# A change to a kernel

A Trainium2 kernel in raw Bass. Each change is traced through the code before it is run; then its result is given, and at the end why.

## The inputs

From the reference program:

~~~python
kernel_name = 'mk_gnn_preln_d4_gnn_r64_228c9c'
~~~

The reference program's inputs, by name, type and shape:

~~~text
x: float32 [100000, 64]
src: int32 [25000]
dst: int32 [25000]
edge_attr_64: float32 [25000, 64]
L0_gnn_memory_weights: float32 [64]
L0_gnn_gru_w_ih: float32 [192, 64]
L0_gnn_gru_w_hh: float32 [192, 64]
L0_gnn_gru_b_ih: float32 [192]
L0_gnn_gru_b_hh: float32 [192]
L0_gnn_wt_w: float32 [4096, 64]
L0_gnn_wt_b: float32 [4096]
L0_gnn_gcn_bias: float32 [64]
L1_gnn_W1: float32 [64, 128]
L1_gnn_b1: float32 [128]
L1_gnn_W2: float32 [128, 64]
L1_gnn_b2: float32 [64]
L2_gnn_W_self: float32 [64, 64]
L2_gnn_W_neigh: float32 [64, 64]
L2_gnn_bias: float32 [64]
L3_gnn_W_att: float32 [4, 64, 64]
L3_gnn_a_src: float32 [4, 64]
L3_gnn_a_dst: float32 [4, 64]
L3_gnn_W_g: float32 [64, 64]
L3_gnn_b_g: float32 [64]
L3_gnn_W_w: float32 [128, 64]
L3_gnn_b_w: float32 [64]
~~~

## The kernel

This version passes the check below. Parts that the changes do not touch are left out, as marked.

~~~python
import numpy as np
import concourse.bass as bass
from concourse import mybir
F32 = mybir.dt.float32
I32 = mybir.dt.int32
ALU = mybir.AluOpType
ACT = mybir.ActivationFunctionType
AX = mybir.AxisListType
N, E, D = 100000, 25000, 64
P = 125
T = E // P
G = 5
GC = T // G
UC = 8
GU = GC // UC
HALF = GC // 2
# ... lines 17 to 19 left out
DU = DC // UC
HC, HU = DC // 2, DU // 2
LONE = 5
DENSE_STAGES = (1,)
RK = 4
HEADS = 4
# ... lines 26 to 30 left out
_NORM, _MOMENTS = 8, 7
def _turn(dense=False, **edge):
    chunk = {"dl": 32, "ds0": 32, "ds1": 32, "df": 1, "dr": 2, "std": 3, "o": 2 * DU,
             "dve": 2 * _NORM + _MOMENTS + 2} if dense else {}
    return {k: edge.get(k, 0) + chunk.get(k, 0) for k in {**edge, **chunk}}
TURN = {
    "rows": _turn(True, gx=16 * HALF, hc=1, std=1, o=GU, dve=_NORM),
# ... lines 38 to 44 stand in the diff
BY_BUFFER = {"xl0": 32, "xl1": 32}
DST_TURN = [
    _turn(True, gd=16 * HALF, xu=1, o=GU, dve=_NORM + 3, std=1),
    {**BY_BUFFER, "xu": 1, "o": GU},
    {**BY_BUFFER, "zl": 32, "xu": 1, "o": GU},
    {"dve": 1, "xu": 1},
    {**BY_BUFFER, "xu": 1, "o": GU, "dve": 1},
]
class Seen:
    def __init__(self):
        self.n, self.g, self.per, self.start = {name: 1 for name in COUNT_FROM_ONE}, None, {}, {}
    def add(self, name, k=1):
        self.n[name] = self.n.get(name, 0) + k
        return self.value(name)
# ... lines 59 to 61 left out
    def by_pairs(self, engine, per, body):
        with engine.Fori(0, G // 2) as k:
            self.enter(k, {name: v if name in ("xl0", "xl1") else 2 * v for name, v in per.items()})
            body(k * 2, 0)
            body(k * 2 + 1, 1)
            self.leave(G // 2)
# ... lines 68 to 70 left out
    def leave(self, turns):
        got = {k: v - self.start.get(k, 0) for k, v in self.n.items() if v != self.start.get(k, 0)}
        assert got == {k: v for k, v in self.per.items() if v}, (got, self.per)
        for k, v in got.items():
            self.n[k] += v * (turns - 1)
        self.g, self.per = None, {}
COUNT_FROM_ONE = ("o", "zu", "am", "hc", "df", "dr", "xu", "ds1")
def gnn_kernel(nc, a, out):
# ... lines 79 to 89 left out
    zt = nc.dram_tensor("zt", (E, D), F32, kind="Internal").ap()
    xt_v = xt.rearrange("(p t) d -> p t d", p=P)
    zt_v = zt.rearrange("(p t) d -> p t d", p=P)
# ... lines 93 to 99 left out
    Xs = sb("Xs", [P, T, D])
    Y = sb("Y", [128, T, D])
    tmpA = sb("tmpA", [P, GC, D])
    tmpB = sb("tmpB", [P, GC, D])
    xdg = sb("xdg", [P, GC, D])
# ... lines 105 to 110 left out
    HT = sb("HT", [128, 2, 512])
    YT = sb("YT", [128, 2, 512])
# ... lines 113 to 126 left out
    S = sb("S", [P, T, HEADS])
# ... lines 128 to 163 left out
    gru = tmpB[0:64, 0:4, :]
    gsm = sb("gsm", [64, 12])
    wtb = din[0:64, 0:2, :]
    BROW_L0, BROW_DENSE, BROW_L1, BROW_L2, BROW_END = range(5)
    W_L0, W_SELF, W_NEIGH, W_ATT, W_HOP = 0, 1, 2, 3, 7
# ... lines 169 to 176 left out
    ones_b = sb("ones_b", [3, P], BF16)
    parts_b = sb("parts_b", [3, 5, D], BF16)
    part = sb("part", [1, 3, 5 * D], BF16)
    rest = sb("rest", [1, 5 * D])
    bcol = sb("bcol", [P, 12])
    mcol = sb("mcol", [P, 16])
    psT = [nc.alloc_psum_tensor(f"psT{i}", [128, 512], F32) for i in range(2)]
    psM = [nc.alloc_psum_tensor(f"psM{i}", [128, 512], F32) for i in range(2)]
# ... lines 185 to 190 stand in the diff
    s_rl = sem("rank_dst_loaded")
    s_ru = sem("rank_dst_used")
    s_rc = sem("rank_chain")
    s_bad = sem("disorder_counted")
    s_nb = sem("disorder_summed")
    s_turns = sem("turns_ready")
# ... lines 197 to 226 left out
    s_xu = sem("dst_rows_updated")
    s_zs = sem("self_parts_stored")
# ... lines 229 to 232 left out
    s_h = sem("h_ready")
# ... lines 234 to 239 left out
    s_ou = sem("unit_used")
# ... lines 241 to 255 left out
    PARTS = [(0, 120), (120, P)]
# ... lines 257 to 299 left out
    def cols(t, g, lo=0, n=GC):
        return t[0:P, bass.ds(g * GC + lo, n)] if len(t.shape) == 2 else t[0:P, bass.ds(g * GC + lo, n), :]
# ... lines 302 to 306 left out
    def unit_rows(ps):
        return ps[0:P, :].rearrange("p (c d) -> p c d", d=D)
    with nc.Block() as block:
        @block.sync
        def _(sp):
            see = Seen()
            def await_(semaphore, count):
                sp.wait_ge(semaphore, count)
                sp.nop(nofuse=True)
            def await_both(semaphores, count):
                for semaphore in semaphores:
                    await_(semaphore, count)
            def dense_load(c):
                for lo, hi in PARTS:
                    sp.dma_start(din[lo:hi, :, :], x_v[lo:hi, bass.ts(c, DC), :]).then_inc(s_dl, 16)
            def dense_store(c):
                for z in range(2):
                    await_(s_dr, see.add("dr"))
                    for lo, hi in PARTS:
                        sp.dma_start(out_v[lo:hi, bass.ds(c * DC + HC * z, HC), :], dout[lo:hi, HC * z:HC * z + HC, :]).then_inc(s_ds[z], 16)
            def dense_stored(chunks):
                for z in range(2):
                    await_(s_ds[z], 32 * (chunks + 1) if z == 0 else 32 * chunks + 1)
            def x_load(g, b):
                for lo, hi in PARTS:
                    sp.dma_start(xd[b][lo:hi, :, :], xt_v[lo:hi, bass.ts(g, GC), :]).then_inc(s_xl[b], 16)
            def x_store(g, b, buffers=xd):
                for lo, hi in PARTS:
                    sp.dma_start(xt_v[lo:hi, bass.ts(g, GC), :], buffers[b][lo:hi, :, :]).then_inc(s_xs, 16)
                await_(s_xs, see.add("xs", 32))
            sp.wait_ge(s_preset, 3)
            for lo, hi in PARTS:
                sp.dma_start(dst_i[lo:hi, :], dst_in[lo:hi, :]).then_inc(s_raw, 16)
                sp.dma_start(src_i[lo:hi, :], src_in[lo:hi, :]).then_inc(s_raw, 16)
            sp.dma_start(next_i[0:P - 1, :], dst_in[1:P, 0:1], allow_slow_non_contiguous=True).then_inc(s_raw, 16)
            for dst, src in loads:
                sp.dma_start(dst, src, allow_slow_non_contiguous=True).then_inc(s_in, 16)
            for lo, hi in PARTS:
                sp.dma_start(node_tab.rearrange("(p n) c -> p (n c)", p=P)[lo:hi, :],
                             tmpA[lo:hi, 0:25, :].rearrange("p a b -> p (a b)")).then_inc(s_ds[0], 16)
            sp.wait_ge(s_raw, 80)
            for lo, hi in PARTS:
                sp.dma_start(src_v[lo:hi, :], src_i[lo:hi, :]).then_inc(s_rawc, 16)
                sp.dma_start(dst_v[lo:hi, :], dst_i[lo:hi, :]).then_inc(s_rawc, 16)
            sp.wait_ge(s_turns, 1)
            rank_turns = sp.value_load(turns_i[0:1, 0:1], min_val=1, max_val=E // RK)
            with sp.Fori(0, rank_turns) as k:
                await_(s_ru, k + 1)
                sp.dma_start(near_i[:, :], a["dst"].rearrange("(a m) -> a m", a=1)[:, bass.ts(k, RK)].to_broadcast([P, RK])).then_inc(s_rl, 16)
            sp.wait_ge(s_rank, 1)
            for lo, hi in PARTS:
                sp.dma_start(rank_v[lo:hi, :], rank_i[lo:hi, :]).then_inc(s_rs, 16)
            sp.wait_ge(s_perm, 1)
            for lo, hi in PARTS:
                sp.dma_start(src_i[lo:hi, :], src_v[lo:hi, :]).then_inc(s_edges, 16)
                sp.dma_start(dst_i[lo:hi, :], dst_v[lo:hi, :]).then_inc(s_edges, 16)
# ... lines 363 to 365 left out
            for k in range(3):
                sp.dma_start(parts_b[k:k + 1, :, :].rearrange("p a b -> p (a b)"), part[:, k, :]).then_inc(s_parts, 16)
            sp.wait_ge(s_set, 1)
            dense_load(0)
            def chunk(c, last=False):
                await_(s_df, see.add("df"))
                if not last:
                    dense_load(c + 1)
                dense_store(c)
            for phase, turns in (("rows", G), ("lone", LONE), ("table", G)):
                with sp.Fori(0, turns) as g:
                    see.enter(g, {"df": 1, "dr": 2})
                    chunk(g + FIRST_CHUNK[phase])
                    see.leave(turns)
            for stage in range(STAGES):
                if stage == 1:
                    sp.wait_ge(s_st, 1)
                    sp.wait_ge(s_perm, 2)
# ... lines 384 to 409 stand in the diff
                def dst_rows(g, b):
                    last = isinstance(g, int) and g == G - 1
                    if stage > 0 and not last:
                        x_load(g + 1, 1 - b)
                    await_(s_xu, see.add("xu"))
                    if stage == 2 and not last:
# ... lines 416 to 418 left out
                    else:
                        await_both(s_out, see.add("out", 16 * HALF))
                if stage == 3:
                    for g in range(G):
                        sp.wait_ge(s_xu, see.add("xu"))
                        for lo, hi in PARTS:
                            sp.dma_start(gt_v[lo:hi, g * GC:(g + 1) * GC, :], Y[lo:hi, g * GC:(g + 1) * GC, :]).then_inc(s_g1, 16)
                    continue
                if stage == 0:
                    def first_rows(g, b):
                        await_(s_df, see.add("df"))
                        dense_load(g + FIRST_CHUNK["dst"] + 1)
                        await_(s_xu, see.add("xu"))
                        x_store(g, b, xd0)
                        dense_store(g + FIRST_CHUNK["dst"])
                    see.by_pairs(sp, {"xu": 1, "xs": 32, "df": 1, "dr": 2}, first_rows)
# ... lines 435 to 444 left out
        def _(pool):
# ... lines 446 to 448 left out
            nc.gpsimd.memset(tmpA[:, :, :], 0.0).then_inc(s_preset, 1)
            nc.gpsimd.memset(ones[:, :], 1.0).then_inc(s_preset, 1)
            nc.gpsimd.memset(BV[:, :, :], 0.0).then_inc(s_preset, 1)
            nc.gpsimd.memset(ones_b[:, :], 1.0).then_inc(s_preset, 1)
            nc.gpsimd.iota(rep_i[:, :], pattern=[[1, T]], base=-NOREP, channel_multiplier=T).then_inc(s_preset, 1)
            nc.gpsimd.memset(epsc[:, :], EPS).then_inc(s_preset, 1)
            for k, semaphore in enumerate((s_o, s_ou, s_zu, s_am, s_hc, s_df, s_dr, s_xu, s_ru, s_ds[1])):
# ... lines 456 to 458 left out
            nc.gpsimd.affine_select(out=ident[:, :], in_=ident[:, :], compare_op=ALU.not_equal, fill=1.0,
                                    base=0, pattern=[[-1, 128]], channel_multiplier=1).then_inc(s_preset, 1)
            def cut_carry_matrices():
                pool.wait_ge(s_kraw, 3)
                nc.gpsimd.affine_select(out=Kc[:, :], in_=Kc[:, :], compare_op=ALU.is_ge, fill=0.0,
                                        base=-1, pattern=[[1, P]], channel_multiplier=-1).then_inc(s_kcut, 1)
                for m in (Bm, KP):
                    nc.gpsimd.affine_select(out=m[:, :], in_=m[:, :], compare_op=ALU.is_ge, fill=0.0,
                                            base=-1, pattern=[[-1, P]], channel_multiplier=1).then_inc(s_kcut, 1)
# ... lines 468 to 473 left out
            def group(g, before, semaphores, issue):
                for z in range(2):
                    if before > 0:
                        pool.wait_ge(semaphores[z], 16 * HALF * before)
                    for t in range(g * GC + z * HALF, g * GC + (z + 1) * HALF):
                        issue(t, semaphores[z])
            def await_(semaphore, count):
                pool.wait_ge(semaphore, count)
                pool.nop(nofuse=True)
# ... lines 483 to 486 left out
            with pool.Fori(0, move_turns) as t:
                for dst, src in ((move_rank, rank_v), (move_src, src_in), (move_dst, dst_in)):
                    nc.gpsimd.dma_start(dst[:, :], src[:, bass.ts(t, 1)], allow_slow_non_contiguous=True).then_inc(s_ml, 16)
                await_(s_ml, t * 48 + 48)
                scatter(src_s, E, move_rank, 0, move_src[:, :], s_mo)
                scatter(dst_s, E, move_rank, 0, move_dst[:, :], s_mo)
                await_(s_mo, t * 32 + 32)
            nc.gpsimd.memset(bcol[:, 11:12], 0.0).then_inc(s_perm, 1)
            def permute_attr():
                pool.wait_ge(s_eac, 16)
                with pool.Fori(0, move_turns) as t:
                    nc.gpsimd.dma_start(move_rank[:, :], rank_v[:, bass.ts(t, 1)], allow_slow_non_contiguous=True).then_inc(s_al, 16)
                    nc.gpsimd.dma_start(move_ea[:, :], ea_in[:, bass.ts(t, 1), :].rearrange("p a d -> p (a d)")).then_inc(s_al, 16)
                    await_(s_al, t * 32 + 32)
                    scatter(ea_s, E, move_rank, 0, move_ea[:, :], s_ao)
                    await_(s_ao, t * 16 + 16)
# ... lines 503 to 539 left out
            for g in range(G):
                pool.wait_ge(s_xu, 6 * G + g + 2)
                group(g, g, s_out, lambda t, s: scatter(out, N, sct_i, t, xd[g % 2][:, t - g * GC, :], s))
            for z in range(2):
                pool.wait_ge(s_out[z], 16 * HALF * G)
        @block.tensor
        def _(pe):
# ... lines 547 to 551 left out
            nc.tensor.matmul(psS[0:P, 0:1], ones[0:P, 0:P], bad[:, 0:1], start=True, stop=True).then_inc(s_nb, 1)
            pe.wait_ge(s_in, NLOAD)
            pe.wait_ge(s_preset, 10)
            done(nc.tensor.transpose(psO[0][:, 0:64], wtb.rearrange("p a b -> p (a b)"), ident[0:64, 0:64]))
# ... lines 556 to 559 left out
            done(nc.tensor.matmul(psS[:, 0:64], ones[0:64, :], diag[0:64, 0, 0:64], start=True, stop=True))
            done(nc.tensor.matmul(psO[1][0:1, 0:64], b1c[:, 1:2], W2[:, :], start=True, stop=True))
            done(nc.tensor.matmul(psO[1][0:1, 64:128], bgc[:, :], wwt[:, 1, :], start=True, stop=True))
            pe.wait_ge(s_act, 4)
            for h in range(HEADS):
                done(nc.tensor.matmul(psM[0][:, 64 * h:64 * h + 64], HT[0:64, 0, 128 * h:128 * h + 128],
                                      wwt[:, 0, :], start=True, stop=True))
            done(nc.tensor.matmul(psM[0][:, 256:320], HT[0:64, 1, 0:128], wwt[:, 1, :], start=True, stop=True))
            pe.wait_ge(s_c1, 1)
            done(nc.tensor.matmul(psO[1][0:P, 128:192], ones[0:1, 0:P], carry[0:1, :], start=True, stop=True))
            pe.wait_ge(s_ids, 2)
            done(nc.tensor.matmul(psS[0:P, 64:64 + P], ones[0:P, 0:P], diag[:, 1, :], start=True, stop=True))
            done(nc.tensor.matmul(psS[0:P, 192:192 + P], ones[0:P, 0:P], diag[:, 2, :], start=True, stop=True))
            pe.wait_ge(s_cnt, 1)
            pe.wait_ge(s_kcut, 3)
            done(nc.tensor.matmul(psS[0:P, 320:321], Kc[:, :], invdeg[:, T - 1:T], start=True, stop=True))
            done(nc.tensor.transpose(psS[0:1, 384:384 + P], c8[:, 0:1], ident[0:P, 0:P]))
            def transposes(src, col, bank):
# ... lines 578 to 602 stand in the diff
                pe.wait_ge(s_h, see.add("h"))
                for k in range(n + 1):
                    if k < n:
                        transposes(src, UC * k, k % 2)
                    if k >= 1:
                        u = k - 1
                        free_result(u)
                        pe.wait_ge(s_ht, see.add("ht"))
                        for q in range(UC // 2):
# ... lines 612 to 628 stand in the diff
                        transposes(src, col + UC * k, k % 2)
                    if 1 <= k <= n:
                        u = k - 1
                        pe.wait_ge(s_ht, see.add("ht"))
# ... lines 633 to 639 stand in the diff
                for u in range(n):
                    if u + 1 < n:
                        transposes(src, UC * (u + 1), (u + 1) % 2)
                    pe.wait_ge(s_ht, see.add("ht"))
                    for z in range(2):
                        half = slice(64 * z, 64 * z + 64)
# ... lines 646 to 652 stand in the diff
                            last = nc.tensor.matmul(psO[u % 2][0:P, 128 * q + 64 * z:128 * q + 64 * z + 64],
                                                    YT[:, z, q * P:(q + 1) * P], W2[:, :], start=False,
                                                    stop=(q == UC // 2 - 1 and z == 1))
                    last.then_inc(s_o, 1)
            def messages(n):
                for u in range(n):
                    src = tmpA if u % 2 == 0 else tmpB
                    pe.wait_ge(s_h, see.add("h"))
                    for k in range(HEADS + 1):
                        if k < HEADS:
                            transposes(src, UC * k, k % 2)
                        if k >= 1:
# ... lines 665 to 668 left out
                            for q in range(UC // 2):
                                last = nc.tensor.matmul(psZ[0:P, 128 * q:128 * q + 128], HT[:, h % 2, q * P:(q + 1) * P],
                                                        BW[:, W_ATT + h, :], start=(h == 0 and q == 0),
                                                       stop=(h == HEADS - 1 and q == UC // 2 - 1))
                            last.then_inc(s_am, 1)
            def carries(kinds, stage):
                for kind in kinds:
                    pe.wait_ge(s_ct, see.add("ct"))
                    if kind == "sum":
                        last = nc.tensor.matmul(psS[0:P, 0:D], Kc[:, :], Y[0:P, T - 1, :], start=True, stop=True)
                    elif kind == "messages":
                        last = nc.tensor.matmul(psS[0:P, 0:D], Kc[:, :], Xs[:, T - 1, :], start=True, stop=True)
                    elif kind == "den":
                        last = nc.tensor.matmul(psS[0:P, 0:HEADS], Kc[:, :], Sd[:, T - 1, :], start=True, stop=True)
                    elif kind == "hold":
                        last = nc.tensor.matmul(psS[0:P, 0:HEADS], Bm[:, :], Sd[:, 0, :], start=True, stop=True)
                    else:
                        last = nc.tensor.matmul(psS[0:P, 0:HEADS * P], ones[0:P, 0:P], diag[:, :, :], start=True, stop=True)
                    last.then_inc(s_cp, 1)
# ... lines 688 to 690 left out
            def dense_relu():
                for half in range(2):
                    relu_units(dh, HC * half, HU, BROW_END)
# ... lines 694 to 697 left out
            with pe.Fori(0, G) as g:
                see.enter(g, turn(CHUNK, h=1, ht=GU, o=GU))
                dense_lin()
                lin(tmpA, 0, GU, W_L0, BROW_L0)
                dense_relu()
                see.leave(G)
            for turns in (LONE, G):
                with pe.Fori(0, turns) as g:
# ... lines 706 to 708 left out
                    see.leave(turns)
            for stage in range(STAGES):
                if stage > 0:
                    per = {1: {}, 2: {"h": 2, "ht": 2 * GU, "o": 2 * GU, "y": GU}, 3: {"h": 2, "ht": 2 * GU, "o": 2 * GU},
                           4: {"h": GU, "ht": HEADS * GU, "zu": GU}}[stage]
                    with pe.Fori(0, G) as g:
                        see.enter(g, turn(CHUNK if stage in DENSE_STAGES else {}, **per))
                        if stage in DENSE_STAGES:
# ... lines 717 to 724 stand in the diff
                        elif stage == 4:
                            messages(GU)
                        see.leave(G)
                carries(CARRY[stage], stage)
                if stage == 1:
                    see.by_pairs(pe, {"h": 1, "ht": GU, "y": 2 * GU, "o": GU}, lambda g, b: mlp_units((tmpA, tmpB)[b], GU))
                elif stage != 3:
                    with pe.Fori(0, G) as g:
                        see.enter(g, turn(CHUNK if stage == 0 else {}, h=1, ht=GU, o=GU))
                        if stage == 0:
                            dense_lin()
                            lin(tmpA, 0, GU, W_L0, BROW_L0)
                            dense_relu()
                        elif stage == 2:
                            lin(tmpB, 0, GU, W_NEIGH, None)
                        else:
                            lin(tmpA, 0, GU, W_HOP, BROW_END)
                        see.leave(G)
# ... lines 743 to 745 left out
        def _(act):
# ... lines 747 to 753 left out
            nc.scalar.activation(HT[0:64, 0, :], psT[0][0:64, :], ACT.Copy).then_inc(s_act, 1)
            nc.scalar.activation(HT[0:64, 1, 0:128], psT[1][0:64, 0:128], ACT.Copy).then_inc(s_act, 1)
            act.wait_ge(s_gate, 3)
            nc.scalar.activation(dinvd[:, :], dinvd[:, :], ACT.Sqrt).then_inc(s_act, 1)
            act.wait_ge(s_pe, 14)
            def evac(bank):
                act.wait_ge(s_tr, see.add("tr"))
                nc.scalar.activation(HT[:, bank, 0:4 * P], psT[bank][:, 0:4 * P], ACT.Copy).then_inc(s_ht, 1)
# ... lines 762 to 776 stand in the diff
                    if k >= 1:
                        relu(k - 1)
            def mlp_units(n):
                for k in range(n + 1):
                    if k < n:
                        free_transposed(k)
                        evac(k % 2)
                    if k >= 1:
                        o = see.value("o") - (2 if k < n else 1)
                        act.wait_ge(s_o, o)
                        for z in range(2):
                            act.wait_ge(s_m, see.add("m"))
                            nc.scalar.activation(YT[:, z, 0:4 * P], psM[z][:, 0:4 * P], ACT.Relu, bias=b1c[:, 0:1]).then_inc(s_y, 1)
# ... lines 790 to 797 left out
            def roots(n, k=sm):
                act.wait_ge(s_var, see.add("var"))
                nc.scalar.activation(k[:, 5, 0:n], k[:, 2, 0:n], ACT.Sqrt, bias=epsc[:, 0:1], scale=1.0 / D).then_inc(s_std, 1)
            def copy_h(dst, src):
                nc.scalar.activation(dst, src, ACT.Copy).then_inc(s_hc, 1)
# ... lines 803 to 820 left out
            with act.Fori(0, G) as g:
                see.enter(g, turn(CHUNK, h=1, tr=GU, o=GU, var=1))
                dense_lin()
                roots(GC)
                act.wait_ge(s_h, see.value("h") - 1)
                see.add("h")
                copy_h(cols(Y, g), tmpA[:, :, :])
                roots(HC)
                lin(GU)
                roots(HC)
                dense_relu(False)
                see.leave(G)
            with act.Fori(0, LONE) as g:
                see.enter(g, CHUNK)
                dense()
                see.leave(LONE)
            with act.Fori(0, G) as g:
                see.enter(g, turn(CHUNK, gt=16 * HALF))
                dense()
                both(act, s_gt, see.add("gt", 16 * HALF))
                nc.scalar.activation(cols(dinvs, g), Tg[:, bass.ts(g, GC), 1], ACT.Sqrt, bias=ones[0:P, 0:1]).then_inc(s_std, 1)
                see.leave(G)
            for stage in range(STAGES):
                if stage > 0:
                    per = {1: {"var": 1}, 2: {"var": 2, "h": 2, "tr": 2 * GU, "o": 2 * GU, "m": GU},
                           3: {"var": 2, "h": 2, "tr": 2 * GU, "o": 2 * GU}, 4: {"h": GU, "tr": HEADS * GU, "am": HEADS * GU}}[stage]
# ... lines 847 to 853 stand in the diff
                            roots(GC)
                            lin(GU)
                        if stage in (2, 3):
# ... lines 857 to 872 stand in the diff
                        see.leave(G - end)
                    if end:
                        src_work(G - 1, last=True)
                if stage != 3:
                    with act.Fori(0, G) as g:
                        see.enter(g, turn(CHUNK if stage == 0 else {}, h=1, tr=GU, o=GU, **({"m": 2 * GU} if stage == 1 else {"var": 1} if stage == 0 else {})))
                        see.add("h")
                        if stage == 0:
                            dense_lin()
                            roots(GC)
                            roots(HC)
                            lin(GU)
                            roots(HC)
                            dense_relu(False)
                        elif stage == 1:
                            mlp_units(GU)
                        else:
                            lin(GU)
                        see.leave(G)
# ... lines 892 to 895 left out
        def _(dve):
            see = Seen()
            v = nc.vector
            def chain(ins):
                ins.then_inc(s_dve, 1)
                see.add("dve")
# ... lines 902 to 995 left out
            v.tensor_tensor(carry[0:1, :], psO[1][0:1, 0:64], bwr[:, 1, :], ALU.add).then_inc(s_c1, 1)
# ... lines 997 to 1037 left out
            v.tensor_scalar(Kc[:, :], psS[0:P, 64:64 + P], dstf[:, T - 1:T], None, ALU.is_equal).then_inc(s_kraw, 1)
            v.tensor_scalar(KP[:, :], psS[0:P, 192:192 + P], dstf[:, 0:1], None, ALU.is_equal).then_inc(s_kraw, 1)
            v.tensor_scalar(Bm[:, :], psS[0:P, 192:192 + P], dstf[:, 0:1], c8[:, 1:2], ALU.is_equal, ALU.mult).then_inc(s_kraw, 1)
# ... lines 1041 to 1062 left out
            def wide(col, n):
                return col.unsqueeze(2).to_broadcast([P, n, D])
            def moments(x, n, k, meanwhile=None):
                for j in range(n):
                    last = v.bn_stats(st[:, j, :], x(j))
                step(last)
                chain(v.tensor_tensor(k[:, 0, :], st[:, 0:n, 1], st[:, 0:n, 4], ALU.add))
                chain(v.tensor_tensor(k[:, 1, :], st[:, 0:n, 1], st[:, 0:n, 4], ALU.subtract))
                chain(v.tensor_tensor(k[:, 2, :], st[:, 0:n, 2], st[:, 0:n, 5], ALU.add))
                settle()
                chain(v.tensor_scalar(k[:, 4, :], k[:, 0, :], 0.5, None, ALU.mult))
                chain(v.scalar_tensor_tensor(k[:, 3, :], k[:, 1, :], D / 4.0, k[:, 1, :], ALU.mult, ALU.mult))
                settle()
                v.tensor_tensor(k[:, 2, :], k[:, 2, :], k[:, 3, :], ALU.add).then_inc(s_var, 1)
                if meanwhile is not None:
# ... lines 1078 to 1086 stand in the diff
                if signal is None:
                    step(ins)
                else:
                    ins.then_inc(signal, 1)
            def group_cols(t, g):
# ... lines 1092 to 1101 stand in the diff
            def half_units(t, z):
                return lambda k: t[:, HC * z + UC * k:HC * z + UC * k + UC, :]
            def dense_moments():
                dve.wait_ge(s_dl, see.add("dl", 32))
                moments(buffer_cols(din), DC, smd)
            def dense_h(z):
                cut = slice(HC * z, HC * z + HC)
                step(v.tensor_tensor(dh[:, cut, :], din[:, cut, :], wide(smd[:, 4, cut], HC), ALU.subtract))
                v.scalar_tensor_tensor(dh[:, cut, :], dh[:, cut, :], 0.0, wide(smd[:, 5, cut], HC), ALU.max, ALU.mult).then_inc(s_h, 1)
            def dense_add(z):
                n = see.add(f"ds{z}", 32)
                dve.wait_ge(s_ds[z], n if z == 0 else n - 32)
                add_units(half_units(dout, z), HU, base=half_units(din, z))
            def dense_norm(z):
                norm_relu(half(dout, z), half(dh, z)(None), HC, signal=s_h)
            def dense_end(ahead=True):
                if ahead:
                    dense_moments()
                for z in range(2):
                    add_units(half_units(dout, z), HU)
                    mark("dr")
# ... lines 1123 to 1135 left out
            HEAD = T - GC
# ... lines 1137 to 1170 left out
            def softmax():
# ... lines 1172 to 1192 left out
                v.tensor_tensor(S[:, :, :], S[:, :, :], Sd[:, :, :], ALU.subtract).then_inc(s_ex, 1)
# ... lines 1194 to 1203 left out
            def weighted(g, u):
                dst = (tmpA if u % 2 == 0 else tmpB)[:, 0:HEADS * UC, :].rearrange("p (h c) d -> p h c d", h=HEADS)
                for h in range(HEADS):
                    last = v.tensor_tensor(dst[:, h, :, :], cols(Xs, g, UC * u, UC),
                                           S[:, bass.ds(g * GC + UC * u, UC), h:h + 1].to_broadcast([P, UC, D]), ALU.mult)
                last.then_inc(s_h, 1)
            def take_messages(g, u):
                dve.wait_ge(s_am, see.add("am", HEADS))
                v.tensor_scalar(cols(Xs, g, UC * u, UC), unit_rows(psZ), 1.0, None, ALU.mult).then_inc(s_zu, 1)
            def src_norm(stage, g):
                both(dve, s_gx, see.add("gx", 16 * HALF))
                rows = group_cols(Xs, g)
                if stage == 1:
                    norm_relu(rows, tmpA[:, :, :], GC)
                    chain(v.tensor_tensor(cols(Xs, g), cols(Xs, g), c1b[:, :].unsqueeze(1).to_broadcast([P, GC, D]), ALU.add))
                    step(v.tensor_tensor(cols(Y, g), cols(Y, g), tmpA[:, :, :], ALU.add))
# ... lines 1220 to 1227 stand in the diff
                dve.wait_ge(s_std, see.add("std"))
                step(v.reciprocal(cols(dinvs, g), cols(dinvs, g)))
                chain(v.tensor_tensor(cols(Y, g), cols(Y, g), wide(cols(dinvs, g), GC), ALU.mult))
            def all_messages(g):
                for u in range(GU + 1):
                    if u < GU:
                        weighted(g, u)
                    if u >= 1:
                        take_messages(g, u - 1)
            def take_scores(dst, g):
                for k in range(GU):
                    dve.wait_ge(s_o, see.add("o"))
# ... lines 1240 to 1252 stand in the diff
            def dst_work(stage, g, b):
                rows = xd0[b] if stage == 0 else xd[b]
                at = lambda k: rows[:, UC * k:UC * k + UC, :]
                if stage == 0:
                    dense_start()
                    both(dve, s_gd, see.add("gd", 16 * HALF))
                elif stage == 1:
                    if not (isinstance(g, int) and g == G - 1):
                        copy_sums(g + 1, 1 - b)
                elif stage == 2:
                    v.tensor_tensor(tmpB[:, :, :], cols(Y, g), wide(cols(invdeg, g), GC), ALU.mult).then_inc(s_h, 1)
                    dve.wait_ge(s_zl, see.add("zl", 32))
                elif stage == 4:
                    v.tensor_tensor(tmpA[:, :, :], cols(Y, g), wide(cols(invdeg, g), GC), ALU.mult).then_inc(s_h, 1)
                if stage in (1, 2, 4):
                    dve.wait_ge(s_xl[b], see.add(f"xl{b}", 32))
                if stage == 0:
                    norm_relu(buffer_cols(rows), tmpA[:, :, :], GC, scale=cols(dinvd, g))
                    step(v.tensor_tensor(tmpA[:, :, :], tmpA[:, :, :], cols(Y, g), ALU.add))
                    v.tensor_tensor(tmpA[:, :, :], tmpA[:, :, :], wide(cols(dinvd, g), GC), ALU.mult).then_inc(s_h, 1)
                    dense_norm(0)
                    add_units(at, GU)
                elif stage == 1:
                    add_units(at, GU)
                elif stage == 2:
                    add_units(lambda k: tmpA[:, UC * k:UC * k + UC, :], GU)
# ... lines 1279 to 1292 left out
            with dve.Fori(0, G) as g:
# ... lines 1294 to 1297 left out
                src_units(g)
                dense_norm(1)
                dense_end()
                see.leave(G)
            with dve.Fori(0, LONE) as g:
                see.enter(g, TURN["lone"])
                dense()
                see.leave(LONE)
            dve.wait_ge(s_hc, see.value("hc"))
            with dve.Fori(0, G) as g:
# ... lines 1308 to 1310 left out
                see.leave(G)
            for stage in range(STAGES):
                if stage == 1:
                    dve.wait_ge(s_ea, 32 * G)
                if stage > 0:
                    def src_work(g, **chunk):
# ... lines 1317 to 1323 stand in the diff
                                scan_sums(Y, Xs, 0, HEAD)
# ... lines 1325 to 1340 stand in the diff
                        see.leave(G - 1)
                    src_work(G - 1, **({"ahead": False} if stage == DENSE_STAGES[-1] else {}))
                if stage in (0, 2, 3):
                    dve.wait_ge(s_hc, see.value("hc"))
                settle()
                if stage == 4:
                    both(dve, s_gx, 16 * HALF * G * 5)
                    dve.wait_ge(s_zu, GU * G + 1)
                lo = HEAD if stage == 3 else 0
                scan_sums(Y, Xs if stage == 3 else Y, lo, T)
                carry_sums(Y)
                if stage == 4:
                    scan_sums(Xs, Xs, 0, T)
                    carry_sums(Xs)
                mark("sum")
                if stage == 1:
                    copy_sums(0, 0)
                see.by_pairs(dve, DST_TURN[stage], lambda g, b: dst_work(stage, g, b))
                if stage == 3:
                    dve.wait_ge(s_g1, 32 * G)
                    step(v.memset(Y[:, :, :], 0.0))
                mark("st")
                if stage == 3:
                    softmax()
_INS = ['x', 'src', 'dst', 'edge_attr_64', 'L0_gnn_memory_weights', 'L0_gnn_gru_w_ih', 'L0_gnn_gru_b_ih',
# ... lines 1366 to 1380 left out
~~~

## The check

Each version is built for the chip and then run in the instruction-level simulator with its race detector on. The run must end, and the outputs must be finite and agree with the reference within bounds. A version can fail by a data race, a semaphore race, a deadlock, NaN or inf, wrong values, a read of memory that it has not written, or a refusal by the build. The simulator fills memory that was never written with NaN and refuses most reads of bytes that still belong to an earlier tile. The race detector takes semaphore waits and drains, with what follows from them, as order. Queue order serves between TensorE's matmuls and transposes, except in the row-tile case below; on another engine it does not order a compute instruction's write after an earlier compute instruction's read, whatever the distance. It also counts as data races, when nothing orders them, two engines on one PSUM bank and 32-partition quadrant, reads included; two matmuls from different row tiles of one tiling mode into one bank and quadrant; and two Pool instructions in which different Q7 cores both read or both write the same 16 partitions, the cores being counted from each operand's start partition. A wait on an engine's compute instruction covers its earlier compute instructions. Most reads of SBUF or PSUM bytes last written under another tensor's name are refused, padding included.

## Change 1, to the kernel above

~~~diff
--- before.py
+++ after.py
@@ -38,7 +38,7 @@
     "lone": _turn(True),
     "table": _turn(True, gt=16 * HALF, std=1, dve=3),
     1: _turn(1 in DENSE_STAGES, gx=16 * HALF, std=1, dve=_NORM + 3),
-    2: _turn(2 in DENSE_STAGES, gx=16 * HALF, hc=1, std=2, o=2 * GU, dve=2 * _NORM, xl0=32, xu=1),
+    2: _turn(2 in DENSE_STAGES, gx=16 * HALF, hc=1, std=2, o=2 * GU, dve=2 * _NORM, xl0=32, xu=1, zs=32),
     3: _turn(3 in DENSE_STAGES, gx=16 * HALF, hc=1, std=2, o=2 * GU, dve=2 * _NORM, xl0=32, xu=1),
     4: _turn(am=HEADS * GU),
 }
@@ -185,6 +185,7 @@
     psO = [nc.alloc_psum_tensor(f"psO{i}", [128, 512], F32) for i in range(2)]
     psZ = nc.alloc_psum_tensor("psZ", [128, 512], F32)
     psS = nc.alloc_psum_tensor("psS", [128, 512], F32)
+    ring = psO + [psZ, psS]
     s_raw = sem("edges_loaded")
     s_rawc = sem("edges_copied")
     s_eac = sem("edge_attr_copied")
@@ -384,26 +385,29 @@
                     for g in range(G):
                         for lo, hi in PARTS:
                             sp.dma_start(Y[lo:hi, g * GC:(g + 1) * GC, :], ea_v[lo:hi, g * GC:(g + 1) * GC, :]).then_inc(s_ea, 16)
-                src_turn = {**({"df": 1, "dr": 2} if stage in DENSE_STAGES else {}),
-                            **({"xu": 1} if stage in (2, 3) else {}), **({"zs": 32} if stage == 2 else {})}
-                end = stage == DENSE_STAGES[-1]
+                src_turn = {**({"df": 1, "dr": 2} if stage in DENSE_STAGES else {}), **({"xu": 1} if stage in (2, 3) else {})}
                 def src_work(g, last=False):
-                    if stage in (2, 3):
+                    if stage == 2:
+                        await_(s_xu, see.add("xu"))
+                        for lo, hi in PARTS:
+                            sp.dma_start(zt_v[lo:hi, bass.ts(g, GC), :], tmpB[lo:hi, :, :]).then_inc(s_zs, 16)
+                        if not last:
+                            x_load(g + 1, 0)
+                    elif stage == 3:
                         x_load(g, 0)
                         await_(s_xu, see.add("xu"))
-                    if stage == 2:
-                        for lo, hi in PARTS:
-                            sp.dma_start(zt_v[lo:hi, bass.ts(g, GC), :], xdg[lo:hi, :, :]).then_inc(s_zs, 16)
-                        await_(s_zs, see.add("zs", 32))
                     if stage in DENSE_STAGES:
                         chunk(g + FIRST_CHUNK[stage], last)
+                if stage == 2:
+                    x_load(0, 0)
                 if src_turn:
-                    with sp.Fori(0, G - end) as g:
+                    with sp.Fori(0, G - 1) as g:
                         see.enter(g, src_turn)
                         src_work(g)
-                        see.leave(G - end)
-                    if end:
-                        src_work(G - 1, last=True)
+                        see.leave(G - 1)
+                    src_work(G - 1, last=stage in (2, DENSE_STAGES[-1]))
+                if stage == 2:
+                    sp.wait_ge(s_zs, 32 * G)
                 def z_load(g):
                     for lo, hi in PARTS:
                         sp.dma_start(tmpA[lo:hi, :, :], zt_v[lo:hi, bass.ts(g, GC), :]).then_inc(s_zl, 16)
@@ -578,25 +582,26 @@
                 for q in range(UC // 2):
                     last = nc.tensor.transpose(psT[bank][:, q * P:(q + 1) * P], pairs(src, col + 2 * q), ident[0:P, 0:P])
                 last.then_inc(s_tr, 1)
-            def bias(k, r):
+            def bias(bank, r):
                 if r is not None:
-                    nc.tensor.matmul(psO[k % 2][0:P, :], ones_b[:, :], parts_b[:, r:r + 1, :].to_broadcast([3, UC, D]),
+                    nc.tensor.matmul(bank[0:P, :], ones_b[:, :], parts_b[:, r:r + 1, :].to_broadcast([3, UC, D]),
                                      start=True, stop=False)
-            def free_result(k):
+            def free_result(k, banks=2):
                 n = see.add("o") - 1
-                pe.wait_ge(s_ou, n if k == 0 else n - 1)
-            def lin(src, col, n, w, r):
+                pe.wait_ge(s_ou, n if k == 0 else n - (banks - 1))
+            def lin(src, col, n, w, r, at=0, banks=psO):
                 pe.wait_ge(s_h, see.add("h"))
                 for k in range(n + 1):
                     if k < n:
                         transposes(src, col + UC * k, k % 2)
                     if k >= 1:
                         u = k - 1
-                        free_result(u)
-                        bias(u, r)
+                        bank = banks[(at + u) % len(banks)]
+                        free_result(at + u, len(banks))
+                        bias(bank, r)
                         pe.wait_ge(s_ht, see.add("ht"))
                         for q in range(UC // 2):
-                            last = nc.tensor.matmul(psO[u % 2][0:P, 128 * q:128 * q + 128], HT[:, u % 2, q * P:(q + 1) * P],
+                            last = nc.tensor.matmul(bank[0:P, 128 * q:128 * q + 128], HT[:, u % 2, q * P:(q + 1) * P],
                                                     BW[:, w, :], start=(r is None and q == 0), stop=(q == UC // 2 - 1))
                         last.then_inc(s_o, 1)
             def score(src, n, v):
@@ -612,17 +617,18 @@
                             last = nc.tensor.matmul(psO[u % 2][0:P, 8 * q:8 * q + 8], HT[:, u % 2, q * P:(q + 1) * P],
                                                     BV[:, v, :], start=True, stop=True)
                         last.then_inc(s_o, 1)
-            def back(u, r):
-                free_result(u)
+            def back(u, r, at, banks):
+                bank = banks[(at + u) % len(banks)]
+                free_result(at + u, len(banks))
                 pe.wait_ge(s_y, see.add("y"))
                 for q in range(UC // 2):
-                    last = nc.tensor.matmul(psO[u % 2][0:P, 128 * q:128 * q + 128], YT[:, u % 2, q * P:(q + 1) * P],
+                    last = nc.tensor.matmul(bank[0:P, 128 * q:128 * q + 128], YT[:, u % 2, q * P:(q + 1) * P],
                                             ident[:, :], is_transpose=True, start=(q == 0), stop=(r is None and q == UC // 2 - 1))
                 if r is not None:
-                    last = nc.tensor.matmul(psO[u % 2][0:P, :], ones_b[:, :], parts_b[:, r:r + 1, :].to_broadcast([3, UC, D]),
+                    last = nc.tensor.matmul(bank[0:P, :], ones_b[:, :], parts_b[:, r:r + 1, :].to_broadcast([3, UC, D]),
                                             start=False, stop=True)
                 last.then_inc(s_o, 1)
-            def relu_units(src, col, n, r):
+            def relu_units(src, col, n, r, at=0, banks=psO):
                 pe.wait_ge(s_h, see.add("h"))
                 for k in range(n + 2):
                     if k < n:
@@ -633,7 +639,7 @@
                         nc.tensor.matmul(psM[u % 2][:, 0:4 * P], BW[:, W_SELF, :], HT[:, u % 2, 0:4 * P],
                                          start=True, stop=True).then_inc(s_m, 1)
                     if k >= 2:
-                        back(k - 2, r)
+                        back(k - 2, r, at, banks)
             def mlp_units(src, n):
                 pe.wait_ge(s_h, see.add("h"))
                 transposes(src, 0, 0)
@@ -646,7 +652,7 @@
                         nc.tensor.matmul(psM[z][:, 0:4 * P], W1[half, :], HT[half, u % 2, 0:4 * P],
                                          start=True, stop=True).then_inc(s_m, 1)
                     free_result(u)
-                    bias(u, BROW_L1)
+                    bias(psO[u % 2], BROW_L1)
                     for z in range(2):
                         pe.wait_ge(s_y, see.add("y"))
                         for q in range(UC // 2):
@@ -717,8 +723,8 @@
                             dense_lin()
                             dense_relu()
                         if stage == 2:
-                            relu_units(tmpA, 0, GU, None)
-                            lin(tmpB, 0, GU, W_SELF, BROW_L2)
+                            lin(tmpB, 0, GU, W_SELF, BROW_L2, 0, ring)
+                            relu_units(tmpA, 0, GU, None, GU, ring)
                         elif stage == 3:
                             score(tmpB, GU, 1)
                             score(tmpA, GU, 0)
@@ -762,15 +768,19 @@
             def free_transposed(k):
                 n = see.add("o") - 1
                 act.wait_ge(s_o, n if k == 0 else n - 1)
-            def lin(n):
+            def lin(n, between=None):
                 for k in range(n):
+                    if k == 2 and between:
+                        between()
                     free_transposed(k)
                     evac(k % 2)
             def relu(u):
                 act.wait_ge(s_m, see.add("m"))
                 nc.scalar.activation(YT[:, u % 2, 0:4 * P], psM[u % 2][:, 0:4 * P], ACT.Relu, bias=b2c[:, 0:1]).then_inc(s_y, 1)
-            def relu_units(n):
+            def relu_units(n, between=None):
                 for k in range(n + 1):
+                    if k == 2 and between:
+                        between()
                     if k < n:
                         free_transposed(k)
                         evac(k % 2)
@@ -847,7 +857,9 @@
                     def src_work(g, last=False):
                         if stage in DENSE_STAGES:
                             dense(last)
-                        if stage < 4:
+                        if stage == 2:
+                            lin(GU, lambda: roots(GC))
+                        elif stage < 4:
                             roots(GC)
                         if stage == 3:
                             see.add("h")
@@ -857,16 +869,18 @@
                             act.wait_ge(s_h, see.add("h"))
                             copy_h(cols(Xs if stage == 3 else Y, g), tmpA[:, :, :])
                         if stage == 2:
-                            roots(GC)
-                            see.add("h")
-                            relu_units(GU)
-                            lin(GU)
+                            if not last:
+                                see.add("h")
+                            relu_units(GU, None if last else lambda: roots(GC))
                         elif stage == 3:
                             lin(GU)
                         elif stage == 4:
                             see.add("h", GU)
                             messages(GU)
-                    end = stage == DENSE_STAGES[-1]
+                    end = stage in (2, DENSE_STAGES[-1])
+                    if stage == 2:
+                        roots(GC)
+                        see.add("h")
                     with act.Fori(0, G - end) as g:
                         see.enter(g, turn(CHUNK if stage in DENSE_STAGES else {}, **per))
                         src_work(g)
@@ -1078,9 +1092,13 @@
                     meanwhile()
                 dve.wait_ge(s_std, see.add("std"))
                 step(v.reciprocal(k[:, 5, :], k[:, 5, :]))
-            def norm_relu(x, dst, n, scale=None, signal=None):
+            def norm_relu(x, dst, n, scale=None, signal=None, free=None):
                 k = sm[:, :, 0:n]
-                moments(x, n, k, lambda: chain(v.tensor_tensor(dst, x(None), wide(k[:, 4, :], n), ALU.subtract)))
+                def subtract_mean():
+                    if free:
+                        free()
+                    chain(v.tensor_tensor(dst, x(None), wide(k[:, 4, :], n), ALU.subtract))
+                moments(x, n, k, subtract_mean)
                 if scale is not None:
                     step(v.tensor_tensor(k[:, 5, :], k[:, 5, :], scale, ALU.mult))
                 ins = v.scalar_tensor_tensor(dst, dst, 0.0, wide(k[:, 5, :], n), ALU.max, ALU.mult)
@@ -1092,10 +1110,10 @@
                 return lambda j: cols(t, g) if j is None else t[0:P, g * GC + j, :]
             def buffer_cols(t):
                 return lambda j: t[:, :, :] if j is None else t[:, j, :]
-            def add_units(at, n, base=None, free=None):
+            def add_units(at, n, base=None, first=0, banks=psO):
                 for k in range(n):
                     dve.wait_ge(s_o, see.add("o"))
-                    v.tensor_tensor(at(k), (base or at)(k), unit_rows(psO[k % 2]), ALU.add).then_inc(s_ou, 1)
+                    v.tensor_tensor(at(k), (base or at)(k), unit_rows(banks[(first + k) % len(banks)]), ALU.add).then_inc(s_ou, 1)
                 dve.wait_ge(s_ou, see.value("o"))
             def half(t, z):
                 return lambda j: t[:, HC * z:HC * z + HC, :] if j is None else t[:, HC * z + j, :]
@@ -1220,8 +1238,8 @@
                 else:
                     dve.wait_ge(s_hc, see.add("hc") - 1)
                     norm_relu(rows, tmpA[:, :, :], GC, signal=s_h)
-            def src_units(g):
-                add_units(lambda k: cols(Xs, g, UC * k, UC), GU)
+            def src_units(g, at=0, banks=psO):
+                add_units(lambda k: cols(Xs, g, UC * k, UC), GU, None, at, banks)
             def table_rows(g):
                 both(dve, s_gt, see.add("gt", 16 * HALF))
                 chain(v.tensor_scalar(cols(rep_i, g), Tg[:, bass.ts(g, GC), 0], float(NOREP), None, ALU.add))
@@ -1240,13 +1258,13 @@
                     v.tensor_scalar(cols(dst, g, UC * k, UC), psO[k % 2][0:P, 0:UC * HEADS].rearrange("p (c h) -> p c h", h=HEADS),
                                     1.0, None, ALU.mult).then_inc(s_ou, 1)
                 dve.wait_ge(s_ou, see.value("o"))
-            def dst_ahead(g):
+            def dst_ahead(free=None):
                 dve.wait_ge(s_xl[0], see.add("xl0", 32))
-                norm_relu(buffer_cols(xdg), tmpB[:, :, :], GC, signal=s_h)
+                norm_relu(buffer_cols(xdg), tmpB[:, :, :], GC, signal=s_h, free=free)
             def take_self_parts():
                 for k in range(GU):
                     dve.wait_ge(s_o, see.add("o"))
-                    v.tensor_scalar(xdg[:, UC * k:UC * k + UC, :], unit_rows(psO[k % 2]), 1.0, None, ALU.mult).then_inc(s_ou, 1)
+                    v.tensor_scalar(tmpB[:, UC * k:UC * k + UC, :], unit_rows(ring[k % len(ring)]), 1.0, None, ALU.mult).then_inc(s_ou, 1)
                 dve.wait_ge(s_ou, see.value("o"))
             def copy_sums(g, b):
                 v.tensor_scalar((tmpA, tmpB)[b][:, :, :], cols(Y, g), 1.0, None, ALU.mult).then_inc(s_h, 1)
@@ -1317,7 +1335,7 @@
                         if stage in DENSE_STAGES:
                             dense(**chunk)
                         if stage == 3:
-                            dst_ahead(g)
+                            dst_ahead()
                             mark("xu")
                             if isinstance(g, int):
                                 dve.wait_ge(s_hc, see.value("hc"))
@@ -1325,16 +1343,18 @@
                         if stage < 4:
                             src_norm(stage, g)
                         if stage == 2:
-                            dst_ahead(g)
-                        if stage == 2:
-                            src_units(g)
                             take_self_parts()
                             mark("xu")
+                            if not isinstance(g, int):
+                                dst_ahead(lambda: dve.wait_ge(s_zs, see.add("zs", 32)))
+                            src_units(g, GU, ring)
                         elif stage == 3:
                             take_scores(Sd, g)
                             take_scores(S, g)
                         elif stage == 4:
                             all_messages(g)
+                    if stage == 2:
+                        dst_ahead()
                     with dve.Fori(0, G - 1) as g:
                         see.enter(g, TURN[stage])
                         src_work(g)
~~~

### Trace

1. Hunks in order.
 - `TURN[2]` gains `zs=32`.
 - `ring = psO + [psZ, psS]` names four PSUM banks.
 - SP, stage 2: the `zt` store now reads `tmpB` instead of `xdg`. The per-trip `await_(s_zs, ...)` goes. `x_load(g + 1, 0)` is issued one trip ahead, after a prologue `x_load(0, 0)`. The trips become G-1 plus one, followed by `sp.wait_ge(s_zs, 32 * G)`.
 - PE: `bias`, `free_result`, `lin`, `back` and `relu_units` take banks and an offset. Stage 2 runs `lin(tmpB)` first, then `relu_units(tmpA)` at offset 5.
 - ACT: `between` hooks place `roots`. Stage 2 has a prologue `roots` and runs G-1 plus one trips.
 - DVE: `norm_relu` takes `free`; `add_units` and `src_units` take banks. `take_self_parts` writes `tmpB`. A `dst_ahead` prologue is added, and `dst_ahead` in the trip waits on `s_zs`. `mark("xu")` moves ahead of `src_units`.

2. Ring slots. GU = 5. `lin` units 0..4 use banks 0,1,2,3,0; `relu_units` units 5..9 use 1,2,3,0,1. Does DVE read the same ones? `take_self_parts` reads `ring[k % 4]`: 0,1,2,3,0. `src_units(g, GU, ring)` reads `(5 + k) % 4`: 1,2,3,0,1. They agree.

3. Reuse of a bank. `s_o` and `s_ou` count from one. Result j (from 0) gives n = j+1, and for `at + u > 0` PE waits `s_ou` >= j-2, so results 0..j-4 have been read. Bank j%4 was last used by j-4. For j=5 (bank 1) result 1 has been read; for j=9, result 5. At the next trip `k == 0` waits for all ten. The bound is exact.

4. Earlier and later users of `psZ` and `psS`. `psS` holds the stage 1 carry, which DVE consumes before its stage 1 destination work and so before the prologue `dst_ahead` raises `s_h` for PE. After stage 2, `carries` waits `s_ct` from DVE, after all `src_units` reads. `psZ` is next written in stage 4 after an `s_h` wait. The two new banks are ordered.

5. `has_written`. `bias(bank, r)` with `start=True` covers 512 columns of the bank for each `lin` unit, and `back` with r None starts at q == 0, whose clear covers the bank. Accumulation stays valid.

6. `s_h` pairing. DVE raises: prologue `dst_ahead` 1, `src_norm(0)` 2, `dst_ahead` for group 1 3, `src_norm(1)` 4, and so on to 10. PE takes `lin(tmpB)` on odd counts and `relu_units(tmpA)` on even ones. ACT skips one in the prologue, waits for the `src_norm` count before `copy_h`, then skips one unless last: ten in all, two per looped trip as `per` demands.

7. Roots and deadlock. ACT in `lin` stops at k == 2 for `src_norm`'s `s_var`; DVE posts that before it needs any result of this trip. In `relu_units` at k == 2 ACT waits for `dst_ahead`'s variance. DVE reaches it after `take_self_parts`, which needs only the five `lin` results that ACT has already evacuated. `s_xl[0]` then needs SP's load after `xu`, already marked. `back(0)` needs result 1 read, which it is. No cycle appears.

8. Loop books. DVE in a looped trip: `xl0` 32, `zs` 32, `std` 2, `xu` 1, `o` 10, `dve` 16; these match `TURN[2]`. SP `xu` 1 matches. Loads of `xd[0]`: 1 + 4 = 5, and `dst_ahead` runs 1 + 4 = 5 times. No assertion trips.

9. `xdg` reuse. If `xd[0]` is `xdg`, as the `s_xl[0]` wait in `dst_ahead` implies, `x_load(g + 1, 0)` follows `xu`. DVE marks that after `dst_ahead` for g has read `xdg` and after a `s_ou` wait. Ordered.

10. `tmpB` within the trips. `take_self_parts` overwrites unit k after `s_o` for unit k, so its transposes have read it. Trip g stores `tmpB` after `xu`, then `dst_ahead` for g+1 waits `s_zs` >= 32(g+1) before `subtract_mean` writes `tmpB`. For g = 0: 32; g = 1: 64; g = 3: 128. Each is the full total of the stores issued so far, so both DMAs have landed. Trips 0 to 3 close.

11. `tmpB` after the last trip, g = 4. `if not isinstance(g, int)` skips `dst_ahead`, so DVE never waits for 160. SP issues the fifth store from `tmpB` after `xu` and waits `sp.wait_ge(s_zs, 32 * G)`, but on SP only. What does DVE write next? It runs `src_units`, waits `s_hc`, then `settle()`, `scan_sums(Y, Y, 0, T)`, `carry_sums(Y)`, `mark("sum")`, then `dst_work(2, 0, 0)`. Its first act is `v.tensor_tensor(tmpB[:, :, :], cols(Y, g), wide(cols(invdeg, g), GC), ALU.mult)`, ahead of `dve.wait_ge(s_zl, see.add("zl", 32))`.

12. Could another wait carry the order? `s_o`, `s_hc` and the carry come from PE and ACT, neither of which waits on `s_zs` in the printed lines. `s_zl` would carry it, since SP loads `zt` after its wait of 160, but that DVE wait stands after the write. `DST_TURN[2]` has no `zs`. The bodies of `scan_sums` and `carry_sums` are left out; their names and arguments concern `Y` and the carry. The previous code stored from `xdg`, so this write had no such partner. The Trainium skill's DMA page says a transfer's data is known to be finished only at its full semaphore count, so the fifth store's read of `tmpB` and DVE's write are unordered.

13. `tmpA` after the last trip. `xu` now precedes `src_units`, so SP may pass 160 while PE still transposes `tmpA` for `relu_units`. `z_load(0)` writes `tmpA`; its call and any wait before it are among the left-out lines, so this stays undecided.

14. The bank ring, counts and in-loop handshakes hold. The unguarded place is the tail: the last `zt` store's read of `tmpB` and the first destination group's overwrite of it are unordered, on every schedule without a connecting wait. The forecast is a data race on `tmpB`, reported by the detector even if the timing lets the store finish early.

Verdict before the run: it fails with a data race (chance of passing: 6 in 100).

### Result

The version failed with a data race.

~~~text
RaceCondition: Single-core race (core 0)
WRITE(tmpB) without proper synchronization with prior op READ(tmpB) that updates self_parts_stored to 144, but this WRITE only waited on self_parts_stored >= 128. The prior op is SDMA packets on HWDGE queue of SP (qSPDynamicHW) engines 0,1,2,3,4,5,6,7,8,9,10,11,12,13,14 (#261 on engine 0).
Prior Instruction I-687 :  SP DMACopy out=[dt.float32@zt_set+10240:[[12800, 120], [1, 2560]]] in=[dt.float32@tmpB_set:[[2560, 120], [1, 2560]]] queue=qSPDynamicHW mode=Copy oob_is_err=True cce_op=AluOpType.bypass single_packet=False ant_dge_precooked=True  update:S[self_parts_stored]+=16
Current Instruction I-13527 : DVE TensorTensor out=[dt.float32@tmpB_set:[[2560, 125], [1, 2560]]] in=[dt.float32@Y_set:R[DVE_tmp_13536][[12800, 125], [1, 2560]], dt.float32@invdeg_set:R[DVE_tmp_13540][[200, 125], [1, 40], [0, 64]]] op=AluOpType.mult  update:S[h_ready]++1
~~~

## Trying a fix

Steps 11 and 12 found this fault. I-687 is SP's `zt` store for g = 4, reading `tmpB`; I-13527 is DVE's `tmpB` write opening `dst_work` in stage 2. DVE's four looped waits end at 128; the fifth store lifts `s_zs` from 128 towards 160, and 144 is its first half. DVE needs 160.

~~~diff
--- before.py
+++ after.py
@@ -1361,4 +1361,6 @@
                         see.leave(G - 1)
                     src_work(G - 1, **({"ahead": False} if stage == DENSE_STAGES[-1] else {}))
+                    if stage == 2:
+                        dve.wait_ge(s_zs, 32 * G)
                 if stage in (0, 2, 3):
                     dve.wait_ge(s_hc, see.value("hc"))
~~~

DVE now passes 160 after its last source trip and before `dst_work` writes `tmpB`, so both halves of the fifth store have landed. SP issues them after `mark("xu")`, already posted, so no cycle arises. The wait stands outside the loop and leaves the `TURN[2]` books alone. The main risk is `z_load(0)` overwriting `tmpA` too early; its guard is not printed, but a wait for the destination phase is likely there. Chance of passing: 80 in 100.

The patched version passed the check.

The run confirms that a DVE wait for 160 removes the race; the patched version was not run on a chip. It cures the fault, but stands ahead of `settle()` and `scan_sums`, so it also orders them after the last store; a wait just before `by_pairs` would order the reported write too. "144 is its first half" means one of two increments: that part carries 120 of 125 rows. The guard on `z_load(0)` was a guess at left-out lines.

## Why change 1 failed

The rule, as the check words it, is that the race detector takes semaphore waits and drains, with what follows from them, as order. A wait held by SP orders SP, and DVE only through something SP signals afterwards and DVE awaits, directly or through other engines.

Before the change the store read `xdg`, and SP's per-trip `await_(s_zs, see.add("zs", 32))` followed it, so the `tmpB` write in `dst_work` had no such partner.

On a chip nothing orders the two either. Whether the scans in between outlast the store was not run.

The trace in hindsight. The forecast was right, by the real cause. Steps 10 to 12 decided it, and they hold.

Step 4 on `psS`, step 9 on `xd[0]` being `xdg`, and step 12 on `scan_sums` and `carry_sums` rested on left-out lines. The message bears out step 12: no other wait carried the order.

Step 13 left `tmpA` against `z_load(0)` open. The patched version adds only a DVE wait, which gives PE's reads of `tmpA` no new order before SP's load, and the check accepts it, so unseen lines likely order that pair.

To carry over. When a DMA store is moved to read a buffer that compute reuses, and its wait is moved into a step that the last trip of the loop skips, check that the final trip's store is also ordered before the next write of that buffer, for example because the writing engine awaits the store, or awaits something signalled after a wait for it. A wait on the issuing engine with nothing after it that the writer awaits does not serve when the writer is another engine.
